# A change to a kernel

A Trainium2 kernel in raw Bass. Each change is traced through the code before it is run; then its result is given, and at the end why.

## The inputs

From the reference program:

~~~python
kernel_name = 'mk_conv_preact_d4_conv_nchw64_r2_4673d9'
~~~

The reference program's inputs, by name, type and shape:

~~~text
x: float32 [8, 32, 128, 128]
L0_conv_conv_w: float32 [32, 32, 3, 3]
L0_conv_conv_b: float32 [32]
L0_conv_bn_gamma: float32 [32]
L0_conv_bn_beta: float32 [32]
L0_conv_filt_x: float32 [1, 1, 3, 3]
L0_conv_filt_y: float32 [1, 1, 3, 3]
L1_conv_weight: float32 [32, 32, 3, 3]
L1_conv_bias: float32 [32]
L1_conv_op_w: float32 [81, 9]
L1_conv_op_b: float32 [81]
L2_conv_gate_w: float32 [1]
L2_conv_gate_b: float32 [1]
L3_conv_w1r: float32 [32, 32, 16, 16]
L3_conv_w1i: float32 [32, 32, 16, 16]
L3_conv_w2r: float32 [32, 32, 16, 16]
L3_conv_w2i: float32 [32, 32, 16, 16]
L3_conv_conv_w: float32 [32, 32, 3, 3]
L3_conv_conv_b: float32 [32]
~~~

## The kernel

This version passes the check below. Parts that the changes do not touch are left out, as marked.

~~~python
from contextlib import ExitStack
import concourse.bass as bass
from concourse import mybir
F32 = mybir.dt.float32
BF16 = mybir.dt.bfloat16
ALU = mybir.AluOpType
ACT = mybir.ActivationFunctionType
AX = mybir.AxisListType
B, C, H, W = 8, 32, 128, 128
P = 128
G = P // C
RB = H // G
PW = W + 2
PLANE = (H + 2) * PW
TAIL = 8
CR = 4
CHUNKS = RB // CR
SPAN = CR * PW
NPX = CR * W
# ... lines 20 to 23 left out
MODES = 16
KX = 2 * MODES
# ... lines 26 to 33 left out
START = 1
# ... lines 35 to 41 left out
QC = C // 4
XROWS = RB + 2
XSPAN = XROWS * PW
HALVES = 2
# ... lines 46 to 54 left out
NCONST = _at
# ... lines 56 to 77 left out
def after(eng, sem, n):
    if n > 0:
        eng.wait_ge(sem, n)
def four_layers(nc, x, conv0_w, conv0_b, bn_gamma, bn_beta, filt_x, filt_y, conv1_w, mix1_w, conv1_b, op_rows,
                gate_w, gate_b, w1r, w1i, w2r, w2i, conv3_w, conv3_b, consts, out):
    def dram(name, shape, dt=F32):
        return nc.dram_tensor(name, shape, dt, kind="Internal")
    PADDED = C * PLANE + TAIL
    pad1 = dram("pad1", (B, PADDED))
    pad3 = dram("pad3", (B, PADDED))
# ... lines 88 to 97 stand in the diff
    def image(t, b):
        return t[b].rearrange("c h w -> h c w")
    def window(t, b, first, n):
        planes = bass.AP(tensor=t, offset=b * PADDED, ap=[[PLANE, C], [RB * PW, G], [1, (RB - CR + 2) * PW + 2 + SPAN]])
        return planes[:, :, first:first + n]
    with ExitStack() as ctx:
        def sb(name, shape, dt=F32):
            return ctx.enter_context(nc.sbuf_tensor(name, shape, dt))
        def once(name):
            return ctx.enter_context(nc.semaphore(name))
        counted = []
        def sem(name):
            counted.append(once(name))
            return counted[-1]
        def two(name, make=once):
            return [make(name + "0"), make(name + "1")]
# ... lines 114 to 119 stand in the diff
        w_conv1 = sb("w_conv1", [P, STACKS, C])
        w_conv0 = sb("w_conv0", [P, 3, 3, C])
        w_conv3 = sb("w_conv3", [P, 3, 3, C])
        bias = sb("bias", [P, 3])
# ... lines 124 to 146 left out
        r2 = sb("r2", [P, W])
        rn = sb("rn", [P, W])
        ra = sb("ra", [P, W])
        rp = sb("rp", [P, 3, PW], BF16)
        gray = sb("gray", [P, W + 4])
        dog = sb("dog", [P, W + 2])
        cs = sb("cs", [P, 3, 2, 4, MODES, B])
        ps = ctx.enter_context(nc.psum_tensor("ps", [P, 8, NPX], F32))
        def part(at, n, rows=P):
            return arena[0:rows, at:at + n]
        def planes(at, width=W):
# ... lines 158 to 166 left out
        xt = [planes(0), planes(4096)]
# ... lines 168 to 175 left out
        xd = [planes(0), planes(8192)]
        ld = [planes(4096), planes(12288)]
        xn3 = [planes(16384, PW), planes(20544, PW)]
        cpad = [part(24704 + XSPAN * n, XSPAN).rearrange("p (r w) -> p r w", w=PW) for n in range(2)]
        lo3 = part(33544, 2 * G * NPX).rearrange("p (a g n) -> p a g n", a=2, g=G)
# ... lines 181 to 186 left out
        xe = [planes(8192), planes(24704)]
        le = [planes(12288), planes(16384)]
        def const(name, rows=P):
            a, b = CONST[name]
            return k[0:rows, a:b]
        dogm = const("dog").rearrange("p (a n) -> p a n", a=5)
        sobm = const("sobel").rearrange("p (a n) -> p a n", a=5)
        dftw = const("dft_w").rearrange("p (r n) -> p r n", r=2)
        idftw = const("idft_w")
        class Norm:
            def __init__(self, name):
                self.stats, self.mean, self.dev, self.var, self.shifted, self.root, self.ready, self.out = (
                    once(f"{name}_{s}") for s in ("stats", "mean", "dev", "var", "shifted", "root", "ready", "out"))
        gn0, gn1, gn2, gn3 = Norm("gn0"), Norm("gn1"), Norm("gn2"), Norm("gn3")
        const_loaded, shift_loaded, bias0_loaded, par_loaded, zero_ready, init_done, op_ready, op_copied, w0_loaded, w3_loaded = (once(n) for n in (
            "const_loaded", "shift_loaded", "bias0_loaded", "par_loaded", "zero_ready", "init_done", "op_ready", "op_copied", "w0_loaded", "w3_loaded"))
        border_done = once("border_done")
        step0, step1, step3 = once("step0"), once("step1"), once("step3")
        conv0_mm, conv0_evac, conv0_stat = (once(n) for n in ("conv0_mm", "conv0_evac", "conv0_stat"))
        x_loaded, y_stored = two("x_loaded"), two("y_stored")
        bn_dev, bn_mat, bn_var, bn_sd, bn_ready = (once(n) for n in ("bn_dev", "bn_mat", "bn_var", "bn_sd", "bn_ready"))
        xt_loaded, yt_loaded, x1_stored, xn1_stored, parts_stored, rows_stored = (two(n) for n in (
            "xt_loaded", "yt_loaded", "x1_stored", "xn1_stored", "parts_stored", "rows_stored"))
        relu_main, relu_done, c5_mm, c3_mm, c3_sq, c5_used, c3_used = (once(n) for n in (
            "relu_main", "relu_done", "c5_mm", "c3_mm", "c3_sq", "c5_used", "c3_used"))
        norm_sq, norm_sum, norm_root, norm_part, norm_split = (once(n) for n in ("norm_sq", "norm_sum", "norm_root", "norm_part", "norm_split"))
        stack_loaded, norms_loaded, l1_stored = (two(n, sem) for n in ("stack_loaded", "norms_loaded", "l1_stored"))
        spread_mm, tanh_done, prod_dve, prod_pool, mix_mm, sum_evac = (sem(n) for n in (
# ... lines 215 to 222 stand in the diff
        xe_loaded, le_loaded, out_stored = two("xe_loaded", sem), two("le_loaded", sem), two("out_stored", sem)
        slice_done, idfth_mm, idfth_copy, idftw_mm, out_mul, out_done = (sem(n) for n in (
            "slice_done", "idfth_mm", "idfth_copy", "idftw_mm", "out_mul", "out_done"))
        def settle(eng):
# ... lines 227 to 230 left out
        HALF = CHUNKS // 2
# ... lines 232 to 234 left out
        def _(sp):
            def rows_in(tile, src, loaded):
                for h0 in (0, H // 2):
                    sp.dma_start(tile[h0:h0 + H // 2, :, :], src[h0:h0 + H // 2]).then_inc(loaded, 16)
            def x_in(b):
                own = x[b].rearrange("c (g r) w -> g c (r w)", g=G)
                rows = x[b].rearrange("c (g r) w -> g c r w", g=G)
                for g in range(G):
                    sp.dma_start(raw[b % 2][C * g:C * g + C, :], own[g]).then_inc(x_loaded[b % 2], 16)
                for g in range(1, G):
                    sp.dma_start(halo[C * g:C * g + C, b % 2, 0, :], rows[g - 1, :, RB - 1, :]).then_inc(x_loaded[b % 2], 16)
                    sp.dma_start(halo[C * g - C:C * g, b % 2, 1, :], rows[g, :, 0, :]).then_inc(x_loaded[b % 2], 16)
            def borders(b):
                for row in (0, H + 1):
                    for c0, n in ((0, W), (W, PW - W)):
                        sp.dma_start(image_rows(pad1, b)[row, :, c0:c0 + n], gray[0:C, 0:n]).then_inc(border_done, 16)
                    sp.dma_start(bass.AP(tensor=parts_dram, offset=b * (3 * PLANE + TAIL) + row * PW, ap=[[PLANE, 3], [1, PW]]),
                                 rp[0:3, 0, :]).then_inc(border_done, 16)
                for pad in (pad1, pad3):
                    sp.dma_start(pad.ap()[b:b + 1, C * PLANE:PADDED], gray[0:1, 0:TAIL]).then_inc(border_done, 16)
                sp.dma_start(parts_dram.ap()[b:b + 1, 3 * PLANE:], rp[0:1, 0, 0:TAIL]).then_inc(border_done, 16)
            sp.dma_start(k[:, :], consts[:, 0:NCONST]).then_inc(const_loaded, 16)
# ... lines 257 to 259 left out
            x_in(1)
            for dst, src in ((op_in, op_rows), (fil[:, 0:TAPS], filt_x.partition_broadcast(P)), (fil[:, TAPS:], filt_y.partition_broadcast(P)),
                             (w_mix[:, :, :], mix1_w), (w_conv1[:, :, :], conv1_w), (bias[:, 1:2], conv1_b), (bias[:, 2:3], conv3_b),
                             (gam[:, 0:C], bn_gamma.partition_broadcast(P)), (gam[:, C:2 * C], bn_beta.partition_broadcast(P)),
# ... lines 264 to 269 stand in the diff
            for b in range(2, B):
                sp.wait_ge(gn0.out, b - 1)
                x_in(b)
                borders(b - 2)
# ... lines 274 to 277 left out
            for h in range(2):
                rows_in(xt[h], image(x, h), xt_loaded[h])
            for half in range(HALVES):
                sp.wait_ge(y_stored[half], 64 * B)
            rows_in(yt[0], image(y_dram, 0), yt_loaded[0])
            sp.wait_ge(gn0.out, B)
            rows_in(yt[1], image(y_dram, 1), yt_loaded[1])
            def shifted_norms(h):
                own = parts_dram.ap()[h:h + 1, 0:3 * PLANE].rearrange("a (c h w) -> (a h) c w", c=3, w=PW)
                sp.wait_ge(norm_split, h + 1)
                sp.dma_start(own[1:H + 1], rp[:, :, :]).then_inc(parts_stored[h % 2], 16)
                sp.wait_ge(parts_stored[h % 2], 16 * (h // 2 + 1))
                shifted = bass.AP(tensor=parts_dram, offset=h * (3 * PLANE + TAIL), ap=[[1, 3], [1, 2 * PLANE + 2 * PW + H * PW]])
                for n, (_, which) in enumerate(PAIRS):
# ... lines 292 to 298 stand in the diff
                    s, q = divmod(j, 4)
                    dy, dx = divmod(min(j, 8), 3)
                    sp.dma_start(stack[C * q:C * q + C, par, s, :, :],
                                 window(pad1, b, (chunk * CR + dy) * PW + dx, SPAN)).then_inc(stack_loaded[par], 16)
            def norms_in(b, chunk):
                par = chunk % 2
                rows = rows_dram.ap()[b].rearrange("k (i e n) -> k e i n", i=G // 2, e=2)
                for e in range(2):
                    sp.dma_start(norms[ROWS2 * e + BIAS_ROWS:ROWS2 * e + KROWS, par, :, :],
                                 rows[:, e, :, chunk * SPAN:chunk * SPAN + SPAN]).then_inc(norms_loaded[par], 16)
            for h in range(B + 1):
                if h + 2 < B:
                    sp.wait_ge(relu_done, 4 * (h + 1))
                    rows_in(yt[h % 2], image(y_dram, h + 2), yt_loaded[h % 2])
                if h == B:
# ... lines 314 to 325 stand in the diff
                    sp.wait_ge(x1_stored[par], 16 * ((h - 1) // 2 + 1))
                    rows_in(xt[par], image(x, h + 1), xt_loaded[par])
# ... lines 328 to 343 stand in the diff
                    b, chunk = divmod(n - 1, CHUNKS)
                    sp.wait_ge(sum_evac, START + EVAC_CREDIT + n)
                    rows = l1_dram[b].rearrange("c (g r) w -> g c (r w)", g=G)[:, :, chunk * NPX:chunk * NPX + NPX]
                    sp.dma_start(rows, lo[:, (n - 1) % 2, :]).then_inc(l1_stored[(n - 1) % 2], 16)
                if n in (2 * CHUNKS + 4, 3 * CHUNKS + 4):
                    t = n // CHUNKS - 2
                    for par in range(2):
                        sp.wait_ge(l1_stored[par], START + 16 * HALF * (t + 1))
                    tail_in(t)
            sp.wait_ge(sum_evac, START + EVAC_CREDIT + B * CHUNKS)
            rows = l1_dram[B - 1].rearrange("c (g r) w -> g c (r w)", g=G)[:, :, RB * W - NPX:RB * W]
            sp.dma_start(rows, lo[:, 1, :]).then_inc(l1_stored[1], 16)
# ... lines 356 to 365 stand in the diff
                sp.dma_start(rows[1:H + 1], xn3[par]).then_inc(xn3_stored[par], 16)
                sp.dma_start(rows[0:1], xn3[par][H - 1:H, :, :]).then_inc(xn3_stored[par], 16)
                sp.dma_start(rows[H + 1:H + 2], xn3[par][0:1, :, :]).then_inc(xn3_stored[par], 16)
                if t + 2 < B:
                    sp.wait_ge(x3_stored[par], 16 * (t // 2 + 1))
                    tail_in(t + 2)
                sp.wait_ge(xn3_stored[par], 48 * (t // 2 + 1))
                after(sp, conv3_mm, 2 * (t - 1))
                bands = bass.AP(tensor=pad3, offset=t * PADDED, ap=[[PLANE, C], [RB * PW, G], [1, XSPAN]])
                for g in range(G):
                    sp.dma_start(cpad[par][C * g:C * g + C, :, :].rearrange("p r w -> p (r w)"), bands[:, g, :]).then_inc(cpad_loaded[par], 16)
            sp.wait_ge(x3_stored[0], 16 * (B // 2))
            sp.wait_ge(gn3.out, 4 * (B - 1))
            for r, t, w in ((0, 0, w1r), (1, 0, w1i), (0, 1, w2r), (1, 1, w2i)):
# ... lines 380 to 385 stand in the diff
                    for xx in range(4):
                        sp.dma_start(spec_dram[MODES * t + 4 * q + xx],
                                     ys[C * q:C * q + C, 4 * t + xx, :, :].rearrange("p b m -> p (b m)")).then_inc(spec_stored, 16)
            sp.wait_ge(spec_stored, 16 * KX)
            sp.dma_start(arena[0:KX, 0:C * B * 2 * MODES], spec_dram.rearrange("x o m -> x (o m)")).then_inc(spec_loaded, 16)
            for par in range(2):
                sp.wait_ge(l3_stored[par], 64 * B)
                sp.wait_ge(x3_stored[par], 16 * (B // 2))
                sp.wait_ge(xn3_stored[par], 48 * (B // 2))
            with sp.Fori(0, B // 2) as i:
# ... lines 396 to 403 stand in the diff
                    sp.dma_start(out[bass.ds(2 * i + par, 1)].rearrange("a c h w -> (a h) c w"), xe[par]).then_inc(out_stored[par], 16)
            for par in range(2):
                sp.wait_ge(out_stored[par], START + 16 * B // 2)
        @block.tensor
        def _(pe):
            def group_means(gn, n):
                pe.wait_ge(gn.stats, n + 1)
                after(pe, gn.shifted, n)
                for half, e in enumerate((1, 4)):
                    m = pe.matmul(ps[:, 4, 0:C], const("mean"), st[:, :, e], start=half == 0, stop=half == 1)
                m.then_inc(gn.mean, 1)
            def group_vars(gn, n):
                pe.wait_ge(gn.dev, n + 1)
                for half in range(2):
                    m = pe.matmul(ps[:, 4, 0:C], const("var"), dev[:, :, half], start=half == 0, stop=half == 1)
                m.then_inc(gn.var, 1)
            def conv(weights, tile, half, bank):
                for tap in range(TAPS):
                    dy, dx = divmod(tap, 3)
                    for j in range(4):
                        r = 4 * CR * half + CR * j + dy
                        for g in range(G):
# ... lines 426 to 430 left out
            pe.wait_ge(w0_loaded, 16 * 3 * G)
            def image_means(b):
                pe.wait_ge(gn0.stats, b + 1)
                after(pe, conv0_evac, 2 * (b - 1))
                pe.matmul(ps[:, 4, 0:1], const("same_o"), agg0[:, 0:1], start=True, stop=True).then_inc(gn0.mean, 1)
                pe.wait_ge(gn0.dev, b + 1)
                pe.matmul(ps[:, 5, 0:1], const("same_o"), col0[:, 2:3], start=True, stop=True).then_inc(gn0.var, 1)
# ... lines 438 to 442 left out
            for b in range(B):
                conv0(b, 0)
                if b + 1 < B:
                    image_means(b + 1)
                    pe.wait_ge(gn0.shifted, b + 2)
                conv0(b, 1)
            pe.wait_ge(bn_dev, 1)
            pe.matmul(ps[:, 0, 0:1], const("same_o"), bagg[:, 0:1], start=True, stop=True).then_inc(bn_mat, 1)
            pe.wait_ge(bn_dev, 2)
            pe.matmul(ps[:, 1, 0:2 * C], const("quarter"), bexp[:, :], start=True, stop=True).then_inc(bn_mat, 1)
# ... lines 453 to 474 left out
            pe.wait_ge(gn1.shifted, B)
# ... lines 476 to 478 left out
            def spread(b, n):
                chunk, s, half = n // ITEMS, n % ITEMS // 2, n % 2
                par, bank = chunk % 2, 2 * (n % SPREADS)
                if n % ITEMS == 0:
                    pe.wait_ge(norms_loaded[par], START + 32 * (b * HALF + chunk // 2 + 1))
                if pool_item(n):
                    pe.wait_ge(tanh_done, START + TANH_CREDIT + b * BATCH_ITEMS + n - SPREADS + 1)
                else:
                    pe.wait_ge(prod_dve, START + DVE_CREDIT + b * DVE_ITEMS + dve_before(n - SPREADS + 1))
# ... lines 488 to 493 left out
            def mix(b, c):
                chunk, s = divmod(c, COMBOS)
                par = chunk % 2
                if s == 0:
                    pe.wait_ge(stack_loaded[par], START + LOAD_STACK * (b * HALF + chunk // 2 + 1))
                    pe.wait_ge(sum_evac, START + b * CHUNKS + chunk)
                    for n in range(STACKS):
                        for g in range(G):
                            pe.matmul(ps[C * g:C * g + C, SUM + par, :], w_conv1[:, n, :],
                                      stack[:, par, n, g, :].rearrange("p (r w) -> p r w", w=PW)[:, :, 0:W], start=n == 0, stop=False)
                pe.wait_ge(prod_dve, START + DVE_CREDIT + b * DVE_ITEMS + dve_before(2 * c + 2))
                pe.wait_ge(prod_pool, START + b * POOL_ITEMS + pool_before(2 * c + 2))
                for g in range(G):
# ... lines 507 to 515 left out
                            spread(b + 1, n - BATCH_ITEMS)
                    mix(b, c)
            for n in range(2 * LEAD):
                spread(0, n)
            with pe.Fori(0, B - 1) as b:
# ... lines 521 to 575 stand in the diff
            pe.wait_ge(dftw_copy, 3 * B)
            pe.wait_ge(conv3_evac, 2 * B)
            for turn in range(4):
                for m_ in range(KX):
                    for q in range(4):
                        grp = (turn + q) % 4
                        x8, ky = 2 * grp + m_ // MODES, m_ % MODES
                        t, xx = divmod(x8, 4)
                        for r in range(2):
                            m = pe.matmul(ps[C * q:C * q + C, grp, 16 * m_:16 * m_ + 16], wm[C * q:C * q + C, r, t, :, xx * MODES + ky],
                                          cs[C * q:C * q + C, 1 - r:3 - r, t, xx, ky, :], start=r == 0, stop=r == 1)
            m.then_inc(spec_mm, 1)
            with pe.Fori(0, B) as b:
                pe.wait_ge(slice_done, START + b + 1)
                for half in range(2):
                    if half == 0:
                        pe.wait_ge(idfth_copy, START + 2 * b)
                    settle(pe)
                    for j in range(8 * half, 8 * half + 8):
                        for q in range(4):
                            c, s = 2 * j + q // 2, q % 2
                            m = pe.matmul(ps[C * q:C * q + C, j // 4, H * (j % 4):H * (j % 4) + H], v2b[:, c, :],
                                          const("idft_h", KX)[:, H * s:H * s + H], start=True, stop=True)
                    m.then_inc(idfth_mm, 1)
                for half in range(2):
                    pe.wait_ge(idfth_copy, START + 2 * b + half + 1)
                    if half == 0:
                        pe.wait_ge(out_mul, START + 8 * b)
                    else:
                        pe.wait_ge(out_mul, START + 8 * b + 4)
                    for c in range(16 * half, 16 * half + 16):
                        rows, at = slice(2 * C * (c % 2), 2 * C * (c % 2) + 2 * C), W * (c % 16 // 4)
# ... lines 608 to 610 left out
        def _(act):
# ... lines 612 to 616 left out
            def band_out(image, tile, half, stored):
                bands = image.rearrange("c (g e j r) w -> e j c g (r w)", g=G, e=HALVES, j=4)
                for j in range(4):
                    act.dma_start(bands[half, j], tile[C * j:C * j + C, half, :, :]).then_inc(stored[half], 16)
# ... lines 621 to 632 left out
            def group_root(gn, n):
                act.wait_ge(gn.shifted, n + 1)
# ... lines 635 to 641 left out
            def relu(h, q):
# ... lines 643 to 650 left out
                nc.scalar.copy(tile[:, :, 0:4], tile[:, :, W:YPW]).then_inc(relu_done, 1)
            def gradient(h, n):
                act.wait_ge(c3_mm, 8 * h + n + 1)
                after(act, c3_used, 8 * h + n - 1)
                nc.scalar.activation(sq[:, n % 2, :], ps[:, 2 + n % 2, :], ACT.Square).then_inc(c3_sq, 1)
            def squares(h, q):
# ... lines 657 to 659 left out
                nc.scalar.activation(sqr[:, QC * q:QC * q + QC, :], xn1[h % 2][:, QC * q:QC * q + QC, 1:W + 1], ACT.Square).then_inc(norm_sq, 1)
# ... lines 661 to 663 left out
            for h in range(B + 1):
                for n in range(8):
# ... lines 666 to 671 left out
                    if n in (1, 2) and h:
                        if n == 1:
                            after(act, xn1_stored[(h - 1) % 2], 16 * ((h - 1) // 2))
                        for q in (2 * n - 2, 2 * n - 1):
                            normalise(gn1, h - 1, q, xn1[(h - 1) % 2], xt[(h - 1) % 2])
# ... lines 677 to 679 left out
                    if n == 6 and h:
                        act.wait_ge(norm_sum, 4 * h)
                        after(act, norm_split, h - 1)
                        nc.scalar.activation(rn[:, :], r2[:, :], ACT.Sqrt).then_inc(norm_root, 1)
            act.wait_ge(xn1_stored[1], 16 * (B // 2))
            def tanh(b, n):
                act.wait_ge(spread_mm, START + b * BATCH_ITEMS + n + 1)
                bank = 2 * (n % SPREADS)
                spread_out = ps[:, bank:bank + 2, :].rearrange("p a n -> p (a n)")
                if pool_item(n):
                    act.wait_ge(mix_mm, START + b * SLOTS + n // 2)
                    nc.scalar.activation(ring[:, n % TRING, :], spread_out, ACT.Tanh).then_inc(tanh_done, 1)
                else:
                    nc.scalar.activation(spread_out, spread_out, ACT.Tanh).then_inc(tanh_done, 1)
            with act.Fori(0, B) as b:
                for n in range(BATCH_ITEMS):
                    tanh(b, n)
# ... lines 697 to 710 stand in the diff
            def conv3_out(t, half):
                act.wait_ge(conv3_mm, 2 * t + half + 1)
                after(act, l3_stored[half], 64 * t)
                for n in range(2):
                    m = nc.scalar.activation(lo3[:, half, 2 * n:2 * n + 2, :].rearrange("p g n -> p (g n)"),
# ... lines 716 to 746 stand in the diff
                    for q in range(4):
                        normalise(gn3, t, q, xn3[t % 2], xd[t % 2])
            act.wait_ge(spec_mm, 1)
            for n in range(8):
                src = ps[:, n // 2, 256 * (n % 2):256 * (n % 2) + 256].rearrange("p (y r b) -> p b r y", y=MODES, r=2)
                nc.scalar.copy(ys[:, n, :, :].rearrange("p b (r y) -> p b r y", r=2), src).then_inc(spec_copy, 1)
            act.wait_ge(spec_loaded, 16)
            act.wait_ge(spec_copy, 8)
            with act.Fori(0, B) as b:
                act.wait_ge(idfth_mm, START + 2 * b)
                nc.scalar.copy(v2b, v2[:, :, bass.ds(b, 1), :].rearrange("p o b m -> p (o b) m")).then_inc(slice_done, 1)
                for half in range(2):
                    act.wait_ge(idfth_mm, START + 2 * b + half + 1)
                    act.wait_ge(idftw_mm, START + 2 * b)
                    for n in range(2):
                        m = nc.scalar.copy(u[:, 8 * half + 4 * n:8 * half + 4 * n + 4, :].rearrange("p a n -> p (a n)"), ps[:, 2 * half + n, :])
                    m.then_inc(idfth_copy, 1)
        def product(eng, b, n):
            chunk, s, half = n // ITEMS, n % ITEMS // 2, n % 2
            par = chunk % 2
            eng.wait_ge(tanh_done, START + TANH_CREDIT + b * BATCH_ITEMS + n + 1)
            if n % ITEMS < SPREADS:
                eng.wait_ge(stack_loaded[par], START + LOAD_STACK * (b * HALF + chunk // 2 + 1))
            pixels = stack[:, par, stack_of(s), 2 * half:2 * half + 2, :].rearrange("p g (r w) -> p (g r) w", w=PW)[:, :, 0:W]
# ... lines 771 to 773 left out
            eng.wait_ge(mix_mm, START + b * SLOTS + n // 2)
# ... lines 775 to 778 left out
        def _(pool):
            for s in counted:
                pool.sem_inc(s, START)
# ... lines 782 to 786 left out
            for b in range(B):
                pool.wait_ge(gn0.shifted, b + 1)
# ... lines 789 to 796 left out
        def _(dve):
# ... lines 798 to 816 left out
            def group_shift(gn, n):
                dve.wait_ge(gn.var, n + 1)
                nc.vector.tensor_scalar(sd[:, :], ps[:, 4, 0:C], GN_EPS, None, ALU.add).then_inc(gn.shifted, 1)
# ... lines 820 to 833 left out
            def image_norm(b):
                par = b % 2
                dve.wait_ge(x_loaded[par], 16 * (3 * G - 2) * (b // 2 + 1))
# ... lines 837 to 846 left out
                nc.vector.scalar_tensor_tensor(out=col0[:, 2:3], in0=col0[:, 1:2], scalar=col0[:, 1:2], in1=agg0[:, 1:2],
                                               op0=ALU.mult, op1=ALU.add).then_inc(gn0.dev, 1)
                dve.wait_ge(gn0.var, b + 1)
                nc.vector.tensor_scalar(col0[:, 3:4], ps[:, 5, 0:1], GN_EPS, None, ALU.add).then_inc(gn0.shifted, 1)
# ... lines 851 to 866 left out
            def operator_rows():
# ... lines 868 to 872 left out
                parts = const("parts", KROWS)
# ... lines 874 to 883 left out
                t.inc(nc.vector.scalar_tensor_tensor(out=op_rest, in0=opf, scalar=parts[:, 1:2], in1=op_rest, op0=ALU.mult, op1=ALU.add))
                t.wait()
                t.inc(nc.vector.scalar_tensor_tensor(out=opf, in0=op_in, scalar=parts[:, 2:3], in1=op_rest, op0=ALU.mult, op1=ALU.add))
                t.wait()
                nc.vector.memset(bsm[:, 1:2], 0.0).then_inc(op_ready, 1)
            def second_filter():
# ... lines 890 to 894 left out
                for f in range(2):
                    fv = fil[:, TAPS * f:TAPS * f + TAPS].rearrange("p (a b) -> p a b", a=3)
                    for a in range(3):
                        for c in range(3):
                            t.inc(nc.vector.scalar_tensor_tensor(out=f5[:, a:a + 3, c:c + 3], in0=fv, scalar=fv[:, a, c:c + 1],
# ... lines 900 to 906 stand in the diff
                        if a == 0:
                            t.inc(nc.vector.tensor_scalar(circ[:, d, :], shift[:, a, :], s, None, ALU.mult))
                        else:
                            t.inc(nc.vector.scalar_tensor_tensor(out=circ[:, d, :], in0=shift[:, a, :], scalar=s, in1=circ[:, d, :],
                                                                 op0=ALU.mult, op1=ALU.add))
# ... lines 912 to 923 left out
            dve.wait_ge(conv0_stat, B * HALVES)
# ... lines 925 to 936 left out
            nc.vector.tensor_scalar(bexp[:, C:2 * C], const("eye_o"), bsm[:, 5:6], None, ALU.mult).then_inc(bn_dev, 1)
            dve.wait_ge(bn_mat, 2)
            t.inc(nc.vector.tensor_copy(bn_m[:, :], ps[:, 1, 0:2 * C]))
            nc.vector.tensor_scalar(sd[:, :], ps[:, 1, C:2 * C], BN_EPS, None, ALU.add).then_inc(bn_var, 1)
# ... lines 941 to 952 left out
            def curvature(h, n):
# ... lines 954 to 957 left out
                nc.vector.tensor_tensor(xs, xs, ps[:, n % 2, :], ALU.add).then_inc(c5_used, 1)
                dve.wait_ge(c3_sq, 8 * h + n + 1)
                dve.wait_ge(c5_used, 8 * h + n + 1)
                nc.vector.tensor_tensor(xs, xs, sq[:, n % 2, :], ALU.add).then_inc(c3_used, 1)
# ... lines 962 to 965 left out
            def channel_sums(h, q):
                dve.wait_ge(norm_sq, 4 * h + 4)
                nc.vector.tensor_reduce(r2[:, 32 * q:32 * q + 32], sqr[:, :, 32 * q:32 * q + 32].rearrange("p c w -> p w c"),
                                        AX.X, ALU.add).then_inc(norm_sum, 1)
            def norm_parts(h):
# ... lines 971 to 983 left out
                nc.vector.tensor_copy(rp[:, 2, 1:W + 1], r2[:, :]).then_inc(norm_split, 1)
# ... lines 985 to 998 left out
            def sum_out(b, chunk):
                par = chunk % 2
                dve.wait_ge(mix_mm, START + MIX_CREDIT + b * SLOTS + (chunk + 1) * COMBOS)
                dve.wait_ge(l1_stored[par], START + 16 * (b * HALF + chunk // 2))
                nc.vector.tensor_scalar(lo[:, par, :], ps[:, SUM + par, :], bias[:, 1:2], None, ALU.add).then_inc(sum_evac, 1)
            def layer1(b, first=False):
                for n in range(BATCH_ITEMS):
                    if not pool_item(n):
                        product(nc.vector, b, n).then_inc(prod_dve, 1)
                    if n % ITEMS == 8:
                        if n > ITEMS:
                            sum_out(b, n // ITEMS - 1)
                        elif not first:
                            sum_out(b - 1, CHUNKS - 1)
            dve.wait_ge(xn1_stored[1], 16 * (B // 2))
            layer1(0, True)
            with dve.Fori(1, B) as b:
                layer1(b)
            sum_out(B - 1, CHUNKS - 1)
            t = Ticks(dve, step3)
# ... lines 1019 to 1025 stand in the diff
                    dve.wait_ge(x2_done, 4 * i + q + 1)
                    m = group_stats(xd[i % 2], QC * q, QC)
# ... lines 1028 to 1037 stand in the diff
                nc.vector.tensor_scalar(ra[:, :], r2[:, :], 0.5, 1.5, ALU.mult, ALU.add).then_inc(gain_done, 1)
                dve.wait_ge(gain_done, i + 1)
                gain = ra[:, :].rearrange("p (a w) -> p a w", a=1).to_broadcast([P, QC, W])
                for q in range(4):
                    nc.vector.tensor_tensor(quarter(ld[i % 2], q), tile[:, QC * q:QC * q + QC, 1:W + 1], gain, ALU.mult).then_inc(att_mul, 1)
                for q in range(4):
                    dve.wait_ge(att_mul, 4 * i + q + 1)
                    nc.vector.tensor_tensor(quarter(xd[i % 2], q), quarter(xd[i % 2], q), quarter(ld[i % 2], q), ALU.add).then_inc(x3_done, 1)
                for q in range(4):
                    dve.wait_ge(x3_done, 4 * i + q + 1)
                    m = group_stats(xd[i % 2], QC * q, QC)
                m.then_inc(gn3.stats, 1)
            tail_sum(0)
            for i in range(B):
                group_deviations(gn2, i, t)
                group_shift(gn2, i)
                group_scale(gn2, i, t)
                attention(i)
                group_deviations(gn3, i, t)
                group_shift(gn3, i)
                group_scale(gn3, i, t)
                if i + 1 < B:
                    tail_sum(i + 1)
                dve.wait_ge(gn3.out, 4 * (i + 1))
                tile = xn3[i % 2]
                nc.vector.tensor_copy(tile[:, :, 0:1], tile[:, :, W:W + 1])
                nc.vector.tensor_copy(tile[:, :, PW - 1:PW], tile[:, :, 1:2]).then_inc(wrap_ready, 1)
# ... lines 1065 to 1071 stand in the diff
                        for q in range(4):
                            def pick(tile):
                                return tile[:, 16 * half:16 * half + 16, :].rearrange("p (n q) w -> p n q w", q=4)[:, :, q, :]
                            g = ps[:, 4 + q, :].rearrange("p (n w) -> p n w", n=4)
                            nc.vector.tensor_tensor(pick(le[par]), pick(le[par]), g, ALU.mult).then_inc(out_mul, 1)
                            dve.wait_ge(out_mul, START + 8 * b + 4 * half + q + 1)
                            nc.vector.tensor_tensor(pick(xe[par]), pick(xe[par]), pick(le[par]), ALU.add).then_inc(out_done, 1)
# ... lines 1079 to 1088 left out
def _constants():
    import numpy as np
    k = np.zeros((P, NCONST + 5 * P), np.float64)
# ... lines 1092 to 1095 left out
    put("mean", np.full((P, P), 1.0 / (2 * H)))
    put("var", np.full((P, P), 1.0 / (H * W)))
# ... lines 1098 to 1160 left out
~~~

## The check

Each version is built for the chip and then run in the instruction-level simulator with its race detector on. The run must end, and the outputs must be finite and agree with the reference within bounds. A version can fail by a data race, a semaphore race, a deadlock, NaN or inf, wrong values, a read of memory that it has not written, or a refusal by the build. The simulator fills memory that was never written with NaN and refuses most reads of bytes that still belong to an earlier tile.

## Change 1, to the kernel above

~~~diff
--- before.py
+++ after.py
@@ -88,10 +88,10 @@
     parts_dram = dram("parts_dram", (B, 3 * PLANE + TAIL), BF16)
     rows_dram = dram("rows_dram", (B, KROWS - BIAS_ROWS, H * PW), BF16)
     y_dram = dram("y_dram", (B, C, H, W)).ap()
-    x1_dram = dram("x1_dram", (B, C, H, W)).ap()
+    x1_dram = dram("x1_dram", (B, H, C, W)).ap()
     l1_dram = dram("l1_dram", (B, C, H, W)).ap()
     l3_dram = dram("l3_dram", (B, C, H, W)).ap()
-    x3_dram = dram("x3_dram", (B, C, H, W)).ap()
+    x3_dram = dram("x3_dram", (B, H, C, W)).ap()
     spec_dram = dram("spec_dram", (KX, C, B * 2 * MODES)).ap()
     def image_rows(t, b):
         return t.ap()[b:b + 1, 0:C * PLANE].rearrange("a (c h w) -> (a h) c w", c=C, w=PW)
@@ -114,6 +114,7 @@
         arena = sb("arena", [P, 40960])
         k = sb("k", [P, NCONST])
         circ = sb("circ", [P, 8, P])
+        ident = sb("ident", [P, P])
         opw = sb("opw", [P, COMBOS, P], BF16)
         norms = sb("norms", [P, 2, G // 2, SPAN], BF16)
         w_mix = sb("w_mix", [P, COMBOS, C])
@@ -215,8 +216,8 @@
             "spread_mm", "tanh_done", "prod_dve", "prod_pool", "mix_mm", "sum_evac"))
         xd_loaded, ld_loaded, x3_stored, xn3_stored, cpad_loaded, l3_stored = (two(n) for n in (
             "xd_loaded", "ld_loaded", "x3_stored", "xn3_stored", "cpad_loaded", "l3_stored"))
-        x2_done, gray_done, dog_mm, dog_copy, sob_mm, sob_sq, mag_sum, mag_root, att_tanh, gain_done, att_mul, x3_done = (once(n) for n in (
-            "x2_done", "gray_done", "dog_mm", "dog_copy", "sob_mm", "sob_sq", "mag_sum", "mag_root", "att_tanh", "gain_done", "att_mul", "x3_done"))
+        x2_done, gray_mm, gray_done, dog_mm, dog_copy, sob_mm, sob_sq, mag_sum, mag_root, att_tanh, gain_done, att_mul, x3_done = (once(n) for n in (
+            "x2_done", "gray_mm", "gray_done", "dog_mm", "dog_copy", "sob_mm", "sob_sq", "mag_sum", "mag_root", "att_tanh", "gain_done", "att_mul", "x3_done"))
         wrap_ready, dfth_mm, dfth_copy, dftw_mm, dftw_copy, conv3_mm, conv3_evac = (once(n) for n in (
             "wrap_ready", "dfth_mm", "dfth_copy", "dftw_mm", "dftw_copy", "conv3_mm", "conv3_evac"))
         wm_loaded, spec_mm, spec_copy, spec_stored, spec_loaded = (once(n) for n in ("wm_loaded", "spec_mm", "spec_copy", "spec_stored", "spec_loaded"))
@@ -264,6 +265,7 @@
                              (gate[:, 0:1], gate_w.partition_broadcast(P)), (gate[:, 1:2], gate_b.partition_broadcast(P))):
                 sp.dma_start(dst, src).then_inc(par_loaded, 16)
             sp.dma_start(arena[:, 38792:38792 + 5 * P], consts[:, NCONST:NCONST + 5 * P]).then_inc(shift_loaded, 16)
+            sp.dma_start(ident[:, :], consts[:, NCONST:NCONST + P]).then_inc(shift_loaded, 16)
             for q in range(G):
                 for dx in range(3):
                     sp.dma_start(w_conv3[C * q:C * q + C, :, dx, :], conv3_w[C * dx:C * dx + C, :, :]).then_inc(w3_loaded, 16)
@@ -292,7 +294,8 @@
                     for dy in range(3):
                         r0 = TAPS * n + 3 * dy
                         first = which * PLANE + dy * PW
-                        sp.dma_start(rows_dram.ap()[h, r0:r0 + 3], shifted[:, first:first + H * PW]).then_inc(rows_stored[h % 2], 16)
+                        sp.dma_start(rows_dram.ap()[h, r0:r0 + 3].rearrange("k (s n) -> s k n", s=16),
+                                     shifted[:, first:first + H * PW].rearrange("k (s n) -> s k n", s=16)).then_inc(rows_stored[h % 2], 16)
             def stack_in(b, chunk):
                 par = chunk % 2
                 for j in range(4 * STACKS):
@@ -314,12 +317,14 @@
                     sp.wait_ge(c3_mm, 8 * (B - 1))
                     sp.wait_ge(xn1_stored[0], 16 * (B // 2))
                     sp.wait_ge(border_done, 16 * BORDERS)
+                    sp.wait_ge(rows_stored[0], 16 * 18 * (B // 2))
+                    norms_in(0, 0)
                     stack_in(0, 0)
                 if h == 0:
                     continue
                 par = (h - 1) % 2
                 sp.wait_ge(gn1.stats, h)
-                sp.dma_start(image(x1_dram, h - 1), xt[par]).then_inc(x1_stored[par], 16)
+                sp.dma_start(x1_dram[h - 1], xt[par]).then_inc(x1_stored[par], 16)
                 sp.wait_ge(gn1.out, 4 * h)
                 sp.dma_start(image_rows(pad1, h - 1)[1:H + 1], xn1[par]).then_inc(xn1_stored[par], 16)
                 if h + 1 < B:
@@ -328,16 +333,16 @@
                 shifted_norms(h - 1)
             for par in range(2):
                 sp.wait_ge(xn1_stored[par], 16 * (B // 2))
-                sp.wait_ge(rows_stored[par], 16 * 18 * (B // 2))
                 sp.wait_ge(x1_stored[par], 16 * (B // 2))
-            norms_in(0, 0)
             def tail_in(t):
-                rows_in(xd[t % 2], image(x1_dram, t), xd_loaded[t % 2])
+                sp.dma_start(xd[t % 2], x1_dram[t]).then_inc(xd_loaded[t % 2], 16)
                 rows_in(ld[t % 2], image(l1_dram, t), ld_loaded[t % 2])
             for n in range(B * CHUNKS):
                 if n + 1 < B * CHUNKS:
                     if n:
                         sp.wait_ge(mix_mm, START + MIX_CREDIT + n * COMBOS)
+                    if n + 1 == CHUNKS:
+                        sp.wait_ge(rows_stored[1], 16 * 18 * (B // 2))
                     norms_in((n + 1) // CHUNKS, (n + 1) % CHUNKS)
                     stack_in((n + 1) // CHUNKS, (n + 1) % CHUNKS)
                 if n:
@@ -356,10 +361,18 @@
             for par in range(2):
                 sp.wait_ge(l1_stored[par], START + 16 * HALF * B)
             sp.wait_ge(mix_mm, START + MIX_CREDIT + B * SLOTS)
+            def bands_out(t):
+                bands = l3_dram[t].rearrange("c (g e j r) w -> e j c g (r w)", g=G, e=HALVES, j=4)
+                for half in range(HALVES):
+                    sp.wait_ge(conv3_evac, 2 * t + half + 1)
+                    for j in range(4):
+                        sp.dma_start(bands[half, j], lo3[C * j:C * j + C, half, :, :]).then_inc(l3_stored[half], 16)
             for t in range(B):
                 par = t % 2
+                if t >= 2:
+                    bands_out(t - 2)
                 sp.wait_ge(x3_done, 4 * (t + 1))
-                sp.dma_start(image(x3_dram, t), xd[par]).then_inc(x3_stored[par], 16)
+                sp.dma_start(x3_dram[t], xd[par]).then_inc(x3_stored[par], 16)
                 sp.wait_ge(gn3.out, 4 * (t + 1))
                 sp.wait_ge(wrap_ready, t + 1)
                 rows = image_rows(pad3, t)
@@ -380,6 +393,8 @@
                 for q in range(4):
                     sp.dma_start(wm[C * q:C * q + C, r, t, :, :],
                                  w[:, :, 4 * q:4 * q + 4, :].rearrange("i o x y -> i o (x y)")).then_inc(wm_loaded, 16)
+            for t in (B - 2, B - 1):
+                bands_out(t)
             sp.wait_ge(spec_copy, 8)
             for t in range(2):
                 for q in range(4):
@@ -396,8 +411,8 @@
                 for par in range(2):
                     sp.wait_ge(out_stored[par], START + 16 * i)
                     settle(sp)
-                    for t, loaded, tile in ((x3_dram, xe_loaded, xe), (l3_dram, le_loaded, le)):
-                        rows_in(tile[par], t[bass.ds(2 * i + par, 1)].rearrange("a c h w -> (a h) c w"), loaded[par])
+                    sp.dma_start(xe[par], x3_dram[bass.ds(2 * i + par, 1)].rearrange("a h c w -> (a h) c w")).then_inc(xe_loaded[par], 16)
+                    rows_in(le[par], l3_dram[bass.ds(2 * i + par, 1)].rearrange("a c h w -> (a h) c w"), le_loaded[par])
                 for par in range(2):
                     sp.wait_ge(out_done, START + 8 * (2 * i + par + 1))
                     settle(sp)
@@ -521,55 +536,73 @@
                 layer1(b)
             layer1(B - 1, True)
             def blur(t):
-                pe.wait_ge(gray_done, 4 * (t + 1))
+                pe.wait_ge(gray_done, t + 1)
                 for d in range(5):
-                    m = pe.matmul(ps[:, 5, 0:W], dogm[:, d, :], gray[:, d:d + W], start=d == 0, stop=d == 4)
+                    m = pe.matmul(ps[:, 5, W:2 * W], dogm[:, d, :], gray[:, d:d + W], start=d == 0, stop=d == 4)
                 m.then_inc(dog_mm, 1)
             def sobel(t):
                 pe.wait_ge(dog_copy, t + 1)
                 for n, d in enumerate((0, 2)):
-                    m = pe.matmul(ps[:, 6, 0:W], sobm[:, n, :], dog[:, d:d + W], start=n == 0, stop=n == 1)
+                    m = pe.matmul(ps[:, 5, 2 * W:3 * W], sobm[:, n, :], dog[:, d:d + W], start=n == 0, stop=n == 1)
                 for d in range(3):
-                    m = pe.matmul(ps[:, 7, 0:W], sobm[:, 2 + d, :], dog[:, d:d + W], start=d == 0, stop=d == 2)
+                    m = pe.matmul(ps[:, 5, 3 * W:4 * W], sobm[:, 2 + d, :], dog[:, d:d + W], start=d == 0, stop=d == 2)
                 m.then_inc(sob_mm, 1)
-            def dft(t):
-                for n in range(4):
-                    pe.wait_ge(gn3.out, 4 * t + n + 1)
-                    after(pe, dfth_copy, 4 * t + n - 1)
-                    for c in range(QC * n, QC * n + QC):
-                        at = 2 * KX * (c % QC)
-                        m = pe.matmul(ps[:, 5 + n % 2, at:at + 2 * KX], xn3[t % 2][:, c, 1:W + 1], const("dft_h"), start=True, stop=True)
-                    m.then_inc(dfth_mm, 1)
+            def dft_rows(t, n):
+                pe.wait_ge(gn3.out, 4 * t + n + 1)
+                after(pe, dfth_copy, 4 * t + n - 1)
+                for c in range(QC * n, QC * n + QC):
+                    at = 2 * KX * (c % QC)
+                    m = pe.matmul(ps[:, 6 + n % 2, at:at + 2 * KX], xn3[t % 2][:, c, 1:W + 1], const("dft_h"), start=True, stop=True)
+                m.then_inc(dfth_mm, 1)
+            def dft_columns(t):
                 pe.wait_ge(dfth_copy, 4 * (t + 1))
+                after(pe, dftw_copy, 3 * t)
                 for half in range(2):
                     for xx in range(4):
                         for q in range(4):
                             for r in range(2):
-                                at = (4 * half + xx) * 2 * MODES
-                                m = pe.matmul(ps[C * q:C * q + C, 7, at:at + 2 * MODES], z[:, :, r, MODES * half + 4 * q + xx],
+                                at = 256 + (4 * half + xx) * 2 * MODES
+                                m = pe.matmul(ps[C * q:C * q + C, 4, at:at + 2 * MODES], z[:, :, r, MODES * half + 4 * q + xx],
                                               dftw[:, r, :], start=r == 0, stop=r == 1)
                 m.then_inc(dftw_mm, 1)
+            def gray_sum(t, n):
+                pe.wait_ge(gn2.out, 4 * t + n + 1)
+                if n == 0:
+                    after(pe, att_tanh, t)
+                for c in range(QC * n, QC * n + QC):
+                    m = pe.matmul(ps[:, 5, 0:W], ident[:, :], xn3[t % 2][:, c, 1:W + 1], start=c == 0, stop=c == C - 1)
+                if n == 3:
+                    m.then_inc(gray_mm, 1)
             def conv3(t, half):
                 if half == 0:
                     pe.wait_ge(cpad_loaded[t % 2], 64 * (t // 2 + 1))
                 after(pe, conv3_evac, 2 * t + half)
                 conv(w_conv3, cpad[t % 2], half, 0).then_inc(conv3_mm, 1)
             pe.wait_ge(w3_loaded, 16 * 3 * G)
+            pe.wait_ge(shift_loaded, 32)
             pe.wait_ge(sum_evac, START + EVAC_CREDIT + B * CHUNKS)
-            for t in range(B + 1):
-                if t:
-                    dft(t - 1)
+            for t in range(B + 2):
+                if t >= 2:
+                    conv3(t - 2, 0)
                 if t < B:
                     group_means(gn2, t)
                     group_vars(gn2, t)
-                if t:
-                    conv3(t - 1, 0)
+                for n in range(4):
+                    if 1 <= t <= B:
+                        dft_rows(t - 1, n)
+                    if t < B and n:
+                        gray_sum(t, n - 1)
+                if t < B:
+                    gray_sum(t, 3)
+                if 1 <= t <= B:
+                    dft_columns(t - 1)
                 if t < B:
                     blur(t)
                     sobel(t)
-                if t:
-                    conv3(t - 1, 1)
+                if t >= 2:
+                    conv3(t - 2, 1)
                 if t < B:
+                    after(pe, dftw_copy, 3 * t)
                     group_means(gn3, t)
                     group_vars(gn3, t)
             pe.wait_ge(wm_loaded, 16 * 16)
@@ -697,14 +730,14 @@
             act.wait_ge(mix_mm, START + MIX_CREDIT + B * SLOTS)
             for par in range(2):
                 act.wait_ge(l1_stored[par], START + 16 * HALF * B)
+            def dft_out(t, n):
+                act.wait_ge(dfth_mm, 4 * t + n + 1)
+                if n == 0:
+                    after(act, dftw_mm, t)
+                nc.scalar.copy(z[:, QC * n:QC * n + QC, :, :].rearrange("p c r x -> p (c r x)"), ps[:, 6 + n % 2, :]).then_inc(dfth_copy, 1)
             def spectrum(t):
-                for n in range(4):
-                    act.wait_ge(dfth_mm, 4 * t + n + 1)
-                    if n == 0:
-                        after(act, dftw_mm, t)
-                    nc.scalar.copy(z[:, QC * n:QC * n + QC, :, :].rearrange("p c r x -> p (c r x)"), ps[:, 5 + n % 2, :]).then_inc(dfth_copy, 1)
                 act.wait_ge(dftw_mm, t + 1)
-                sp_ = ps[:, 7, 0:8 * 2 * MODES].rearrange("p (x r y) -> p r x y", x=8, r=2)
+                sp_ = ps[:, 4, 256:256 + 8 * 2 * MODES].rearrange("p (x r y) -> p r x y", x=8, r=2)
                 for n, (r, sign) in enumerate(((1, -1.0), (0, 1.0), (1, 1.0))):
                     nc.scalar.activation(cs[:, n, :, :, :, t:t + 1].rearrange("p t x y b -> p (t x) (y b)"),
                                          sp_[:, r, :, :], ACT.Copy, scale=sign).then_inc(dftw_copy, 1)
@@ -716,31 +749,35 @@
                                              ps[:, 2 * n:2 * n + 2, :].rearrange("p a n -> p (a n)"),
                                              ACT.Identity, bias=bias[:, 2:3])
                 m.then_inc(conv3_evac, 1)
-                act.wait_ge(conv3_evac, 2 * t + half + 1)
-                band_out(l3_dram[t], lo3, half, l3_stored)
-            for t in range(B + 1):
-                if t:
-                    spectrum(t - 1)
+            for t in range(B + 2):
                 if t < B:
                     group_root(gn2, t)
                     after(act, xn3_stored[t % 2], 48 * (t // 2))
                     after(act, dfth_mm, 4 * (t - 1))
-                    for q in range(4):
+                for q in range(4):
+                    if t < B:
                         normalise(gn2, t, q, xn3[t % 2], xd[t % 2])
-                if t:
-                    conv3_out(t - 1, 0)
+                    if 1 <= t <= B:
+                        dft_out(t - 1, q)
+                if t < B:
+                    act.wait_ge(gray_mm, t + 1)
+                    nc.scalar.copy(gray[:, 2:W + 2], ps[:, 5, 0:W]).then_inc(gray_done, 1)
+                if t >= 2:
+                    conv3_out(t - 2, 0)
                 if t < B:
                     act.wait_ge(dog_mm, t + 1)
-                    nc.scalar.copy(dog[:, 1:W + 1], ps[:, 5, 0:W]).then_inc(dog_copy, 1)
+                    nc.scalar.copy(dog[:, 1:W + 1], ps[:, 5, W:2 * W]).then_inc(dog_copy, 1)
                     act.wait_ge(sob_mm, t + 1)
-                    nc.scalar.activation(r2[:, :], ps[:, 6, 0:W], ACT.Square)
-                    nc.scalar.activation(rn[:, :], ps[:, 7, 0:W], ACT.Square).then_inc(sob_sq, 1)
+                    nc.scalar.activation(r2[:, :], ps[:, 5, 2 * W:3 * W], ACT.Square)
+                    nc.scalar.activation(rn[:, :], ps[:, 5, 3 * W:4 * W], ACT.Square).then_inc(sob_sq, 1)
                     act.wait_ge(mag_sum, t + 1)
                     nc.scalar.activation(rn[:, :], ra[:, :], ACT.Sqrt).then_inc(mag_root, 1)
                     act.wait_ge(mag_root, t + 1)
                     nc.scalar.activation(r2[:, :], rn[:, :], ACT.Tanh, scale=gate_h[:, 0:1], bias=gate_h[:, 1:2]).then_inc(att_tanh, 1)
-                if t:
-                    conv3_out(t - 1, 1)
+                if 1 <= t <= B:
+                    spectrum(t - 1)
+                if t >= 2:
+                    conv3_out(t - 2, 1)
                 if t < B:
                     group_root(gn3, t)
                     act.wait_ge(att_mul, 4 * (t + 1))
@@ -900,7 +937,7 @@
                                                                  in1=f5[:, a:a + 3, c:c + 3], op0=ALU.mult, op1=ALU.add))
                             t.wait()
             def circulants(taps):
-                dve.wait_ge(shift_loaded, 16)
+                dve.wait_ge(shift_loaded, 32)
                 for d in taps:
                     for a in range(5 if d < 5 else 3):
                         s = f5[:, a, d:d + 1] if d < 5 else f3[:, 3 * a + d - 5:3 * a + d - 4]
@@ -1019,7 +1056,7 @@
             def tail_sum(i):
                 for q in range(4):
                     if q == 0:
-                        dve.wait_ge(xd_loaded[i % 2], 32 * (i // 2 + 1))
+                        dve.wait_ge(xd_loaded[i % 2], 16 * (i // 2 + 1))
                         dve.wait_ge(ld_loaded[i % 2], 32 * (i // 2 + 1))
                     nc.vector.tensor_tensor(quarter(xd[i % 2], q), quarter(xd[i % 2], q), quarter(ld[i % 2], q), ALU.add).then_inc(x2_done, 1)
                 for q in range(4):
@@ -1028,10 +1065,6 @@
                 m.then_inc(gn2.stats, 1)
             def attention(i):
                 tile = xn3[i % 2]
-                for q in range(4):
-                    dve.wait_ge(gn2.out, 4 * (i + 1))
-                    nc.vector.tensor_reduce(gray[:, 2 + 32 * q:34 + 32 * q], tile[:, :, 1 + 32 * q:33 + 32 * q].rearrange("p c w -> p w c"),
-                                            AX.X, ALU.add).then_inc(gray_done, 1)
                 dve.wait_ge(sob_sq, i + 1)
                 nc.vector.scalar_tensor_tensor(out=ra[:, :], in0=r2[:, :], scalar=MAG_EPS, in1=rn[:, :], op0=ALU.add, op1=ALU.add).then_inc(mag_sum, 1)
                 dve.wait_ge(att_tanh, i + 1)
@@ -1065,7 +1098,7 @@
             with dve.Fori(0, B // 2) as i:
                 for par in range(2):
                     b = 2 * i + par
-                    dve.wait_ge(xe_loaded[par], START + 32 * (i + 1))
+                    dve.wait_ge(xe_loaded[par], START + 16 * (i + 1))
                     dve.wait_ge(le_loaded[par], START + 32 * (i + 1))
                     for half in range(2):
                         dve.wait_ge(idftw_mm, START + 2 * b + half + 1)
~~~

### Trace

1. The diff, hunk by hunk.
   - `x1_dram` and `x3_dram` become (B, H, C, W).
   - New SBUF `ident` [128,128]; new semaphore `gray_mm`; a second DMA on `shift_loaded`.
   - The `rows_dram` copies are split as "k (s n) -> s k n", s=16.
   - `norms_in(0, 0)` moves into `h == B`; the wait for `rows_stored[1]` moves to `n + 1 == CHUNKS`.
   - The `xd` load in `tail_in` and the `xe` load use one DMA each; the DVE counts follow.
   - `bands_out` moves the l3 stores from ACT to SP, two images late.
   - PE: gray, blur and Sobel share bank 5; row DFT uses banks 6/7; column DFT uses bank 4, columns 256:512; conv3 lags by two images.
   - ACT: `dft_out` is split out, a gray copy is added, `spectrum` moves later.
   - DVE: gray reduction and its `gn2.out` wait removed.

2. DRAM layouts. `sp.dma_start(x1_dram[h - 1], xt[par])` pairs (128,32,128) with a tile of that shape. `tail_in` reads `x1_dram[t]` in the same order, after both `x1_stored` waits. The load adds 16 per use, and DVE waits `16 * (i // 2 + 1)`: 16, 16, 32, ..., 64. For `xe`, "a h c w -> (a h) c w" matches the x3 store; the count is `START + 16 * (i + 1)`. Both agree.

3. Rows copy. H*PW = 128*130 = 16640 = 16*1040. Both sides become (16,3,1040). The largest source end is 2*PLANE + 2*PW + H*PW, exactly the extent of `shifted`. Still 18 DMAs an image, so 288 per image stays right.

4. Does `norms_in(0, 0)` read rows not yet written? At h = 8, `shifted_norms(0..6)` have been issued; parity 0 covers images 0,2,4,6, so 16*18*4 is reachable, and image 0 is in it. `shifted_norms(7)` follows and is not waited for there. CHUNKS = 32/4 = 8, so image 1 is first read at n = 7, where `rows_stored[1]` is awaited in full. Images 0 to 7 are all covered from then on.

5. Is `ident` an identity? It is the first 128 columns of the shift block; the line that fills it is left out. `circulants` uses `shift[:, a, :]` from a=0 for both the 5-tap and 3-tap filters, and `relu` wraps by `tile[:, :, 0:4]` from `tile[:, :, W:YPW]`, a causal layout. A causal layout shared by both filters makes shift 0 the identity. Printed lines support it but do not prove it. Both DMAs share `shift_loaded`; the waits ask for the full 32 on DVE and on PE.

6. Gray accumulation. `start=c == 0, stop=c == C - 1` spans four calls, with `dft_rows` between them. The Trainium skill says a start flag clears the written bits of the entire bank in the quadrants written. The interleaved matmuls go to banks 6/7, so bank 5's bits survive. Blur and Sobel start later in bank 5, after the gray group has been copied. Sobel's second start follows a completed first group. All operands are fp32 SBUF, output fp32 PSUM.

7. Bank 5 collisions. ACT copies gray after `gray_mm`; PE meanwhile does bank 4, then blur waits for `gray_done`. ACT copies dog after `dog_mm`; Sobel waits for `dog_copy`. ACT squares after `sob_mm`; PE's next bank 5 write is `gray_sum(t+1, 0)`, behind `att_tanh >= t+1`, which follows both squares through `sob_sq`, `mag_sum` and `mag_root`. No overlap.

8. Bank 4: can `dft_columns(t-1)` meet DVE reading the gn2 variance? For t=3, `gray_sum(3, 3)` first waited for `gn2.out` 16, which follows `gn2.shifted`. For t=8 `dfth_copy` 32 follows `gn3.out` 32 and the last `gn3.shifted`. `group_means(gn3, t)` waits `dftw_copy` 3t, which is exactly `spectrum(t-1)` complete. `group_means(gn2, t+1)` waits for stats that DVE issues after its gn3 reads. At t=0 both guards are vacuous and nothing is there. The bank is serial.

9. Banks 6/7 and `z`. `dft_rows(t, n)` waits `dfth_copy` 4t+n-1: for n=2 that is the copy of n=0, same bank. `dft_out(t, 0)` waits `dftw_mm` t before overwriting `z`. Layer 1's sum banks are released by the final `sum_evac` wait.

10. The removed DVE wait on `gn2.out`: does `attention` still order its read of `xn3`? `sob_sq` comes after `sob_mm`, PE had waited for `gn2.out` 4t+4 in `gray_sum`, and ACT's own normalisations precede. `normalise(gn3, t)` overwrites `xn3` only after `att_mul`, which follows `gray_mm`. For image t, `dfth_mm` 4(t-1) covers `dft_rows(t-2)`. ACT's write to `gray` for t+1 follows `gray_mm`, which follows `blur(t)` on PE; the skill says matmuls complete in program order. The earlier border reads of `gray` were finished by `border_done`.

11. Could conv3's lag deadlock? At t=2: PE `conv3(0,0)` needs `cpad_loaded` from SP turn 0, which needs `wrap_ready` 1, produced by DVE turn 0. ACT `conv3_out(0,0)` comes after the gray copy; PE reaches `conv3(0,1)` after Sobel and needs `conv3_evac` 1. SP turn 2 waits `conv3_evac` 1 and 2, while `tail_in(2)` and the xn3 stores for image 0 were issued in turn 0. At t=5, `conv3_out(3,0)` waits `l3_stored` 192, from bands 0,1,2, the last at SP turn 4; its `conv3_evac` comes from ACT turn 4. At t=8, 9 only conv3 and the last DFT remain, and SP stores 6 and 7 after the `wm` loads. Each wait points to an earlier turn or earlier position.

12. Does `wm` overwrite a cpad still in use by the now later `conv3(6)`? Its placement is left out. Its size is 2*2*32*64 = 8192 words, and its waits, `x3_stored[0]` and `gn3.out` 28, match words 0 to 8192, the xd[0]/ld[0] area. cpad starts at 24704. `xe[1]` does overlap cpad, but its load follows all `l3_stored`, hence every conv3 evacuation.

13. cpad reuse: SP turn t waits `conv3_mm` 2(t-1), i.e. images through t-2, the last user of that parity. `lo3` is rewritten only after 64t on `l3_stored`, and each store waits its own `conv3_evac`. `ident` adds 512 bytes a partition; the total cannot be formed.

14. Weighing. No wait points forward and no bank is shared in time. The riskiest new access is the column DFT in bank 4 beside the group statistics, closed by `after(pe, dftw_copy, 3 * t)` and by `gn2.out` in `gray_sum`. The residue is the unseen content of shift 0 and the unseen `wm` address, both backed by indirect lines. The forecast is that the version passes.

Verdict before the run: it passes the check (chance of passing: 87 in 100).

### Result

The version passed the check.

## Why change 1 passed

A near version failed with a data race:

~~~text
PsumBankConflict: PSUM bank conflict (core 0): PE WRITE(ps) and the earlier Activation READ(ps) both use PSUM bank 4, partitions 0-31, and nothing orders them: the earlier instruction is Activation instruction #3570 and engine PE is only synchronized with Activation instructions through #3567.
Prior Instruction I-18774 : ACT Activation out=[dt.float32@cs_set+2048:[[3072, 128], [8, 128]]] in=[dt.float32@ps_set+2320:[[4096, 128], [32, 8], [1, 16]], 0, 1, 0] func=ActivationFunctionType.Copy  update:S[dftw_copy]++1
[cut]
~~~

From that version to this one:

~~~diff
--- before.py
+++ after.py
@@ -603,4 +603,5 @@
                     conv3(t - 2, 1)
                 if t < B:
+                    after(pe, dftw_copy, 3 * t)
                     group_means(gn3, t)
                     group_vars(gn3, t)
~~~

The change puts the column DFT into bank 4, columns 256 and up, beside the group statistics in columns 0:C. It also moves `spectrum(t - 1)` behind the gate's Tanh on ACT. The Trainium skill's PSUM page says two engines on one bank and quadrant collide even at disjoint columns.

At t = 1 `group_means(gn3, 1)` waits for `gn3.stats` 2. DVE reaches that through `att_tanh` 2, which ACT signals before the three spectrum copies. Nothing in that chain waits for the copies. The line `after(pe, dftw_copy, 3 * t)` waits for 3, all three copies of image 0.

The near version lacks only this line. Its message names an ACT read at `ps_set+2320`: 2048 starts bank 4, and 272 = 256 + 16 is the r = 1 half. The output `cs_set+2048` is the third copy (n = 2, image 0). ACT #3570 as that copy makes #3567 likely the Tanh, the last ACT work that PE knew of. The message does not print the PE instruction; it is likely the first matmul of `group_means(gn3, 1)`. In the other direction, `dft_columns` comes after `gray_sum(t, 3)`, whose wait on `gn2.out` puts DVE's reads of the gn2 statistics first.

On a chip. No chip run of this version is shown, and a pass in the simulator leaves that open.

The trace in hindsight. The forecast was right. Step 8 decided it: `group_means(gn3, t)` waits for `dftw_copy` 3t, which is 3 at t = 1, and step 14 names the same line as the riskiest spot. Step 5 rested on the left-out line that fills the shift block and inferred that shift 0 is the identity; step 12 inferred the place of `wm`. The pass settles both for the values and races checked, and also that `ident` fits, which step 13 left open.

To carry over. When a PSUM result moves into a bank that another group already uses and its reader moves later on its engine, check that the next matmul into that bank waits for the last of those reads, even when the columns are disjoint.
